# A change to a kernel

A Trainium2 kernel in raw Bass. Each change is traced through the code before it is run; then its result is given, and at the end why.

## The inputs

From the reference program:

~~~python
kernel_name = 'mk_hybrid_d1_jaxref_r8_04bc92'
~~~

The reference program's inputs, by name, type and shape:

~~~text
L0_attn_a_x: float32 [4, 1024, 128]
L0_attn_a_W_q: float32 [128, 64]
L0_attn_a_W_k: float32 [128, 64]
L0_attn_a_W_v: float32 [128, 64]
L0_attn_a_W_o: float32 [64, 128]
L0_attn_b_time_decay: float32 [128]
L0_attn_b_time_mix_k: float32 [128]
L0_attn_b_time_mix_v: float32 [128]
L0_attn_b_time_mix_r: float32 [128]
L0_attn_b_Wk: float32 [128, 128]
L0_attn_b_Wv: float32 [128, 128]
L0_attn_b_Wr: float32 [128, 128]
L0_attn_b_Wo: float32 [128, 128]
L0_ffn_router_W: float32 [128, 8]
L0_ffn_router_b: float32 [8]
L0_ffn_W1: float32 [8, 128, 512]
L0_ffn_b1: float32 [8, 512]
L0_ffn_W2: float32 [8, 512, 128]
L0_ffn_b2: float32 [8, 128]
~~~

## The kernel

This version passes the check below. Parts that the changes do not touch are left out, as marked.

~~~python
from contextlib import ExitStack
import concourse.bass as bass
from concourse import mybir
ALU = mybir.AluOpType
ACT = mybir.ActivationFunctionType
F32 = mybir.dt.float32
BF16 = mybir.dt.bfloat16
I32 = mybir.dt.int32
AX_X = mybir.AxisListType.X
P = 128
GT = 4
EPS = 1e-5
ROUND = 16582912.0
NB = 3
ND = 16
NW = 8
RW = 132
RSTD = P
MEAN = P + 1
GATE = P + 2
IDC = P + 3
NOWHERE = 65536
# ... lines 23 to 29 stand in the diff
    if n > 0:
        eng.wait_ge(sem, n)
def batch_of(batches, g):
    return next(b for b, groups in enumerate(batches) if g in groups)
def batch_ending(batches, g):
    return next((b for b, groups in enumerate(batches) if groups[-1] == g), None)
def hybrid_block(nc, x, w_q, w_k, w_v, w_o, time_decay, mix_v, mix_r, rw_v, rw_r, rw_o,
                 router_w, router_b, w1b, w2, b2, out):
    B, T, D = x.shape
    H = w_q.shape[1]
    E, _, W1C = w1b.shape
    DF = w2.shape[1]
    assert D == P and 2 * H == P
    TOK = B * T
    NT = TOK // P
    NG = NT // GT
    assert T // P // GT == 2
    assert NORM_BATCHES[-1][-1] == ROUTE_BATCHES[-1][-1] == NG - 1
    C = DF // P
    ST = NT + E - 1
    GW = GT * P
    YC = P + 1 + E
    VC = H + E
    KC = VC + H
    LASTB = len(ROUTE_BATCHES) - 1
    LASTG = NG - 1
    for b, slots in STAGES[:-1]:
        before_it = sum(n for last, n in STAGES if last < b)
        assert (before_it + slots - 1) * P < (ROUTE_BATCHES[b][-1] + 1) * GW - E * (P - 1)
    assert sum(slots for _, slots in STAGES) == ST and STAGES[-1][0] == LASTB
    CAP = TOK + P
    CAPT = CAP // P
    SPARE = E - 1
# ... lines 63 to 70 left out
    with ExitStack() as ctx:
# ... lines 72 to 77 left out
        bank0 = psum("bank0", [P, 512])
# ... lines 79 to 82 left out
        bank = [bank0, pair1[:, 0], pair1[:, 1], bank3, pair4[:, 0], pair4[:, 1], pair6[:, 0], pair6[:, 1]]
        mix_pair = [pair1, pair4]
        ident = sb("ident", [P, P])
        center = sb("center", [P, P])
        causal = sb("causal", [P, P])
        before = sb("before", [P, P], BF16)
# ... lines 89 to 114 left out
        w2s = sb("w2s", [P, E, C, D])
# ... lines 116 to 154 left out
        posb = [sb(f"posb{b}", [P, GT * len(groups) + 1, E]) for b, groups in enumerate(ROUTE_BATCHES)]
# ... lines 156 to 173 left out
        xsn = [sb(f"xsn{b}", [P, D]) for b in range(NB)]
        xsT = [sb(f"xsT{b}", [P, P]) for b in range(NB)]
        w1s = [sb(f"w1s{b}", [P, W1C]) for b in range(NW)]
        hT = [sb(f"hT{b}", [P, C, P]) for b in range(NB)]
# ... lines 178 to 187 left out
        s_w2 = sem("s_w2")
# ... lines 189 to 192 left out
        BOTH = "st1 rs1 xn xT xTe st2 rs2 lead oh pos posb place xnew lgs".split()
        AS = {n: sem(f"a_{n}") for n in BOTH + ("qkp vp rel v phi z zq kvT kv scores am upd state o oe y "
                                                "dmax rden lold lnew").split()}
# ... lines 196 to 208 left out
        s_w1 = [sem(f"s_w1_{b}") for b in range(NW)]
        s_sct = [sem(f"s_sct{b}") for b in range(ND)]
        s_xsn = sem("s_xsn")
        s_xsT = sem("s_xsT")
        s_xsTe = sem("s_xsTe")
        s_hA = sem("s_hA")
        s_hD = sem("s_hD")
# ... lines 216 to 219 left out
        s_ys = sem("s_ys")
        def stage_of_batch(b):
            return next(s for s, (last, _) in enumerate(STAGES) if b <= last)
        def stage_slots(s):
            first = sum(n for _, n in STAGES[:s])
            return range(first, first + STAGES[s][1])
        def stage_of_slot(i):
            return next(s for s in range(len(STAGES)) if i in stage_slots(s))
        def rows_of_stage(s):
            return GT * sum(len(groups) for b, groups in enumerate(ROUTE_BATCHES) if stage_of_batch(b) == s)
# ... lines 230 to 252 left out
        def _(sp):
# ... lines 254 to 261 left out
            for l in range(2):
# ... lines 263 to 272 left out
                if l == 0:
# ... lines 274 to 277 left out
                    sp.dma_start(b2b[:].rearrange("p e d -> p (e d)"),
                                 b2.rearrange("e d -> (e d)").rearrange("(o n) -> o n", o=1).to_broadcast([P, E * D])
                                 ).then_inc(s_w2, 16)
                    for e in range(E):
                        sp.dma_start(w2s[:, e], w2[e].rearrange("(c f) d -> f c d", c=C)).then_inc(s_w2, 16)
# ... lines 283 to 301 left out
        def _(pool):
            nc.gpsimd.memset(neg_half[:], -0.5)
            nc.gpsimd.memset(ident[:], 0.0)
# ... lines 305 to 307 left out
            nc.gpsimd.affine_select(out=ident[:], in_=ident[:], compare_op=ALU.not_equal, fill=1.0, base=0,
# ... lines 309 to 311 left out
            def late_constants():
# ... lines 313 to 330 left out
                for s, (_, slots) in enumerate(STAGES):
                    first = stage_slots(s)[0]
                    nc.gpsimd.iota(slot_i[:, first:first + slots], pattern=[[1, slots]], base=0,
# ... lines 334 to 351 left out
            def row_scales(S, b):
                groups = ROUTE_BATCHES[b]
# ... lines 354 to 360 left out
                p = g % 2
                pool.wait_ge(AS["z"], g + 1)
                pool.wait_ge(AS["phi"], g + 1)
                after(pool, AS["y"], g - 1)
                nc.gpsimd.tensor_tensor(op[p][0:H, :], zT[p][:], qk[p][0:H, :], ALU.mult).then_inc(AS["zq"], 1)
            def old_logits(g):
                pool.wait_ge(AS["kv"], g + 1)
                pool.wait_ge(AS["rs1"], 3 * (batch_of(NORM_BATCHES, g) + 1))
                nc.gpsimd.tensor_tensor(lold[:, tiles(g)], kv[g % 2][:, :, H:VC], per_tile(std1[:, tiles(g)], GT),
                                        ALU.mult).then_inc(AS["lold"], 1)
            def rows_ready(l, S, g):
                b = batch_of(ROUTE_BATCHES, g)
                pool.wait_ge(S["xnew"], g + 1)
                pool.wait_ge(S["rs2"], 2 * (b + 1))
                pool.wait_ge(s_gate[l], 2 * (b + 1))
                pool.wait_ge(S["place"], b + 1)
            def send_tile(l, t):
                b = batch_of(ROUTE_BATCHES, t // GT)
                pool.indirect_dma_start(sorted_rows[l], bass.IndirectOffsetOnAxis(ap=place[:, t:t + 1], axis=0),
                                        rows[:, t, :], None).then_inc(s_sent[l][stage_of_batch(b)], 16)
            def send(l, S, g, half=None):
                if half != 1:
                    rows_ready(l, S, g)
                for t in range(g * GT + (GT // 2 if half == 1 else 0), (g + 1) * GT - (GT // 2 if half == 0 else 0)):
                    send_tile(l, t)
            def scatter(l, i):
                b = i % ND
                pool.wait_ge(s_ys, l * ST + i + 1)
                pool.indirect_dma_start(x_new[l], bass.IndirectOffsetOnAxis(ap=xs[b][:, IDC:IDC + 1].bitcast(I32),
                                                                            axis=0),
                                        ys[b][:], None, bounds_check=TOK - 1, oob_is_err=False
                                        ).then_inc(s_sct[b], 16)
# ... lines 393 to 399 stand in the diff
                pool.indirect_dma_start(x_new[0], bass.IndirectOffsetOnAxis(ap=pad[:, IDC:IDC + 1].bitcast(I32), axis=0),
                                        pad[:, 0:P], None, bounds_check=TOK - 1, oob_is_err=False
                                        ).then_inc(s_sent[0][0], 16)
            scales(AS, 0)
            late_constants()
            for b in range(1, len(NORM_BATCHES) - 1):
                scales(AS, b)
            first_indirect()
            for k in range(NG + 1):
                if k == 2:
                    scales(AS, len(NORM_BATCHES) - 1)
                if (b := batch_ending(ROUTE_BATCHES, k - 3)) is not None:
                    row_scales(AS, b)
                if 0 <= k - 1 < NG:
                    z_dot_q(k - 1)
                if k - 4 >= 0:
                    send(0, AS, k - 4, 0)
                if 0 <= k - 1 < NG:
                    old_logits(k - 1)
                if k - 4 >= 0:
                    send(0, AS, k - 4, 1)
            send(0, AS, 5)
            row_scales(AS, LASTB)
            experts(0)
            for b in range(3):
                scales(BS, b)
            for k in range(NG + 1):
                if k == 1:
                    scales(BS, 3)
                    scales(BS, 4)
                if (b := batch_ending(ROUTE_BATCHES, k - 2)) is not None:
                    row_scales(BS, b)
                if k - 3 >= 0:
                    send(1, BS, k - 3)
            row_scales(BS, LASTB)
            experts(1)
        @block.scalar
        def _(act):
# ... lines 438 to 457 left out
            def evac_xT(S, g, read):
                act.wait_ge(S["xT"], g + 1)
                after(act, S[read], g - 1)
                nc.scalar.copy(xnT[g % 2][:], bank[0][:]).then_inc(S["xTe"], 1)
            def lexp(l, S, b):
                t = span(ROUTE_BATCHES[b])
# ... lines 464 to 468 left out
                nc.scalar.activation(ex[:], bank[1][:], ACT.Exp)
                nc.scalar.activation(rl[:], bank[1][:], ACT.Relu).then_inc(AS["rel"], 1)
            def evac_v(g):
                act.wait_ge(AS["vp"], g + 1)
                after(act, AS["kvT"], g - 1)
                nc.scalar.copy(vT[g % 2][:], bank[2][0:VC, :]).then_inc(AS["v"], 1)
            def evac_kv(g):
                act.wait_ge(AS["kvT"], g + 1)
                after(act, AS["o"], g - 1)
                after(act, AS["lold"], g - 1)
                nc.scalar.copy(kv[g % 2][:, :, VC:KC], bank[1][:, 0:GT * H].rearrange("p (j c) -> p j c", j=GT))
                nc.scalar.copy(kv[g % 2][:, :, 0:VC], bank[3][:, 0:GT * VC].rearrange("p (j c) -> p j c", j=GT)
                               ).then_inc(AS["kv"], 1)
            def evac_o(g):
                act.wait_ge(AS["o"], g + 1)
                after(act, AS["y"], g - 1)
                nc.scalar.copy(op[g % 2][H:P, :], bank[5][H:P, :]).then_inc(AS["oe"], 1)
            def output_weights():
                act.wait_ge(s_wc_pe, 2)
                nc.scalar.copy(woT[:], bank[3][:, 0:H]).then_inc(s_wc_act, 1)
                act.wait_ge(s_wc_pe, 3)
                nc.scalar.copy(wox[H:P, D + 1:YC], bank[3][H:P, H:H + E]).then_inc(s_wc_act, 1)
            def load_w1(l, i):
                after(act, s_rA, l * ST + i - NW + 1)
                after(act, s_rD, l * ST + i - NW + 1)
                act.wait_ge(s_etab[l], 2 * (stage_of_slot(i) + 1))
                e = act.value_load(etab[0:1, i:i + 1], min_val=0, max_val=E - 1)
                act.dma_start(w1s[i % NW][:], w1b[bass.ds(e, 1)].rearrange("o d f -> (o d) f")
                              ).then_inc(s_w1[i % NW], 16)
            def attn_slot(k):
                if k < NG:
                    phi_parts(k)
# ... lines 501 to 508 stand in the diff
                    norm(AS, k + 2)
                if k < NG:
                    evac_v(k)
                if 0 <= k - 1 < NG:
                    evac_o(k - 1)
# ... lines 514 to 521 stand in the diff
                src = mix_pair[g % 2][:].rearrange("t b (j w d) -> t b j w d", j=2, w=2)
                for i in range(2):
                    last = nc.scalar.activation(sg[:, 2 * i:2 * i + 2], src[:, i, :, 1], ACT.Tanh, scale=0.5)
                last.then_inc(BS["sig"], 1)
            def evac_x2T(g):
                act.wait_ge(BS["x2T"], g + 1)
                after(act, BS["logits"], g - 1)
                nc.scalar.copy(x2T[g % 2][:], bank[3][:]).then_inc(BS["x2Te"], 1)
            def mix_slot(k):
                if k + 1 < NG:
                    evac_xT(BS, k + 1, "mix")
                if 0 <= k - 1 < NG:
                    gates_of_mix(k - 1)
                if k + 2 < NG:
# ... lines 536 to 550 stand in the diff
                    after(act, s_hD, l * ST + i - NB + 1)
                    nc.scalar.copy(xsT[i % NB][:], bank[i % 2][:, 0:P]).then_inc(s_xsTe, 1)
                def relu(i):
                    act.wait_ge(s_hA, l * ST + i + 1)
                    after(act, s_ye, l * ST + i - NB + 1)
                    for c in range(on_act(i)):
                        last = nc.scalar.activation(hT[i % NB][:, c], bank[2 + i % 2][:, c * P:(c + 1) * P], ACT.Relu,
# ... lines 558 to 567 stand in the diff
                    if i + 1 < ST:
# ... lines 569 to 576 stand in the diff
            nc.scalar.copy(wc[:], bank[1][:, 0:3 * H + E]).then_inc(s_wc_act, 1)
            evac_xT(AS, 0, "vp")
            norm(AS, 1)
            for k in range(NG + 1):
                attn_slot(k)
                if k == 0:
                    output_weights()
                if k == 1:
                    act.wait_ge(s_wmix, 16 * 6)
                    nc.scalar.activation(edec[:], vec[:, 0:1], ACT.Exp).then_inc(s_decay, 1)
                    act.wait_ge(s_decay, 1)
                    nc.scalar.activation(decay[:], edec[:], ACT.Exp, scale=-1.0).then_inc(s_decay, 1)
            experts(0)
            norm(BS, 0)
            evac_xT(BS, 0, "mix")
            norm(BS, 1)
            for k in range(NG + 1):
                mix_slot(k)
            experts(1)
        @block.vector
        def _(dve):
            def moments(S, w, g):
                done = S[("st1", "st2")[w - 1]]
                stats = (stats1, stats2)[w - 1]
                for t in range(g * GT, (g + 1) * GT):
                    last = nc.vector.bn_stats(stats[:, t], val(t))
                last.then_inc(done, 1)
                dve.wait_ge(done, 2 * g + 1)
                for t in range(g * GT, (g + 1) * GT):
                    to = mv1[:, t] if w == 1 else rows[:, t, MEAN:MEAN + 2]
                    last = nc.vector.bn_aggr(to, stats[:, t])
                last.then_inc(done, 1)
            def first_moments(l, g):
                dve.wait_ge(s_x_in[g], 16 * (l + 1))
                moments((AS, BS)[l], 1, g)
            def choose(l, S, b, half=None):
                t = span(ROUTE_BATCHES[b])
                n = GT * len(ROUTE_BATCHES[b])
# ... lines 615 to 618 left out
                    ins.then_inc(s_route[l], 1)
                    dve.wait_ge(s_route[l], done[0])
                rev = rev8[:].unsqueeze(1).to_broadcast([P, n, E])
                if half != 1:
                    logits_of(l, S, b, t, n, step)
                if half != 0:
                    argmax_of(S, b, t, n, rev, step)
            def logits_of(l, S, b, t, n, step):
                dve.wait_ge(S["rs2"], 2 * (b + 1))
                if l == 0:
                    dve.wait_ge(AS["lold"], ROUTE_BATCHES[b][-1] + 1)
                    step(nc.vector.tensor_tensor(lsum[:, t], lnew[:, t], lold[:, t], ALU.add))
                    sums = lsum[:, t]
                elif b == LASTB:
                    dve.wait_ge(S["lnew"], 1)
                    sums = lnew[:, t]
                else:
                    dve.wait_ge(S["logits"], ROUTE_BATCHES[b][-1] + 1)
                    sums = bank[6][:, 0:n * E].rearrange("p (j e) -> p j e", e=E)
                nc.vector.tensor_tensor(ls[:, t], sums, per_tile(column(RSTD, t), n), ALU.mult
                                        ).then_inc(S["lgs"], 1)
                dve.wait_ge(S["lgs"], b + 1)
                step(nc.vector.tensor_tensor(lg[:, t], ls[:, t], rtb[:].unsqueeze(1).to_broadcast([P, n, E]),
                                             ALU.add))
                step(nc.vector.tensor_reduce(mx[:, t], lg[:, t], AX_X, ALU.max))
            def argmax_of(S, b, t, n, rev, step):
                nc.vector.tensor_tensor(ld[:, t], lg[:, t], per_tile(mx[:, t], n), ALU.subtract
                                        ).then_inc(S["lead"], 1)
                dve.wait_ge(S["lead"], b + 1)
                step(nc.vector.scalar_tensor_tensor(out=rv[:, t], in0=ld[:, t], scalar=0.0, in1=rev,
                                                    op0=ALU.is_equal, op1=ALU.mult))
                step(nc.vector.tensor_reduce(top[:, t], rv[:, t], AX_X, ALU.max))
                nc.vector.tensor_tensor(oh[:, t], rev, per_tile(top[:, t], n), ALU.is_equal).then_inc(S["oh"], 1)
# ... lines 652 to 658 stand in the diff
                                        so_far.unsqueeze(1).to_broadcast([P, n + 1, E]), ALU.add
                                        ).then_inc(S["posb"], 1)
                dve.wait_ge(S["posb"], 2 * b + 1)
                nc.vector.tensor_tensor(pick[:, t], posb[b][:, 0:n], oh[:, t], ALU.mult).then_inc(S["posb"], 1)
                dve.wait_ge(s_le[l], b + 1)
                nc.vector.tensor_reduce(sm[:, t], le[:, t], AX_X, ALU.add).then_inc(s_gate[l], 1)
                dve.wait_ge(S["posb"], 2 * b + 2)
                with nc.allow_low_precision(reason="whole numbers below 2**24"):
                    nc.vector.tensor_reduce(place[:, t], pick[:, t], AX_X, ALU.add).then_inc(S["place"], 1)
                dve.wait_ge(s_gate[l], 2 * b + 1)
                nc.vector.reciprocal(column(GATE, t), sm[:, t]).then_inc(s_gate[l], 1)
                if b == LASTB:
                    nc.vector.tensor_copy(ends[:], posb[b][0:1, n]).then_inc(s_ends[l], 1)
            outs = pair6[:, :, 0:2 * YC].rearrange("p b (j c) -> p b j c", c=YC)
            def by_bank(a):
                return a.rearrange("p (b j) -> p b j", b=2)
            def denominators(g):
                t = tiles(g)
                dve.wait_ge(AS["y"], g + 1)
                nc.vector.tensor_scalar(by_bank(dmax[:, t]), outs[:, :, :, D], 1e-6, None, ALU.max
                                        ).then_inc(AS["dmax"], 1)
                dve.wait_ge(AS["dmax"], g + 1)
                nc.vector.reciprocal(rden[:, t], dmax[:, t]).then_inc(AS["rden"], 1)
            def add_attention(g):
                t = tiles(g)
                dve.wait_ge(AS["rden"], g + 1)
                nc.vector.tensor_tensor(lnew[:, t].rearrange("p (b j) e -> p b j e", b=2), outs[:, :, :, D + 1:YC],
                                        by_bank(rden[:, t]).unsqueeze(3).to_broadcast([P, 2, 2, E]), ALU.mult
                                        ).then_inc(AS["lnew"], 1)
                for j in range(GT):
                    v = val(g * GT + j)
                    last = nc.vector.scalar_tensor_tensor(out=v, in0=outs[:, j // 2, j % 2, 0:D],
                                                          scalar=rden[:, g * GT + j:g * GT + j + 1], in1=v,
# ... lines 692 to 721 left out
            def last_attn_slot():
                denominators(LASTG - 1)
                mask_scores(LASTG)
                slot_table(0, 0, (0, 1, 2))
                add_state(LASTG)
                placed(0, AS, LASTB - 2)
                add_attention(LASTG - 1)
                choose(0, AS, LASTB - 1)
            def attn_slot(k):
# ... lines 731 to 736 left out
                if (b := batch_ending(ROUTE_BATCHES, k - 4)) is not None and b < LASTB - 1:
# ... lines 738 to 742 left out
                if (b := batch_ending(ROUTE_BATCHES, k - 3)) is not None and b < LASTB:
                    choose(0, AS, b)
                if 0 <= k - 2 < NG:
                    dve.wait_ge(AS["xnew"], k - 1)
                    moments(AS, 2, k - 2)
# ... lines 748 to 774 left out
            def mix_slot(k):
# ... lines 776 to 779 left out
                if (b := batch_ending(ROUTE_BATCHES, k - 3)) is not None and b < LASTB:
                    placed(1, BS, b)
                if k == NG - 1:
                    slot_table(1, 0, (0, 1, 2))
                if (b := batch_ending(ROUTE_BATCHES, k - 2)) is not None and b < LASTB:
                    choose(1, BS, b)
                if 0 <= k - 1 < LASTG - 1:
                    dve.wait_ge(BS["xnew"], k)
                    moments(BS, 2, k - 1)
# ... lines 789 to 793 left out
            def keep_logits():
                t = span(ROUTE_BATCHES[LASTB])
                dve.wait_ge(BS["logits"], NG)
                nc.vector.tensor_copy(lnew[:, t], bank[6][:, 0:GT * len(ROUTE_BATCHES[LASTB]) * E].rearrange(
# ... lines 798 to 802 left out
            def slot_table(l, s, parts):
                n = [sum(TABLE_STEPS) * s + (0, 2, 5)[s] + sum(TABLE_STEPS[:parts[0]])]
                final = s == len(STAGES) - 1
                b, count = STAGES[s]
                where = stage_slots(s)
                i = slice(where[0], where[0] + count)
# ... lines 809 to 812 left out
                def per_slot(a):
                    return a.unsqueeze(1).to_broadcast([1, count, E])
                if 0 in parts:
                    so_far = posb[b][0:1, GT * len(ROUTE_BATCHES[b])]
# ... lines 817 to 825 left out
                if 1 in parts:
                    nc.vector.tensor_tensor(past[:, i], slot_i[:, i].unsqueeze(2).to_broadcast([1, count, E]),
# ... lines 828 to 839 left out
                if 3 in parts:
                    step(nc.vector.tensor_scalar(cover[:, s, 1:E + 1], cumt[:, s], float(count), None, ALU.min))
# ... lines 842 to 863 left out
                last.then_inc(s_setup_dve, 1)
            def experts(l):
                def norm_rows(i):
                    b = i % ND
                    dve.wait_ge(s_xs[b], dmas(l, i, ND))
                    after(dve, s_xsT, l * ST + i - NB + 1)
                    nc.vector.tensor_scalar(xsn[i % NB][:], xs[b][:, 0:D], xs[b][:, MEAN:MEAN + 1],
                                            xs[b][:, RSTD:RSTD + 1], ALU.subtract, ALU.mult).then_inc(s_xsn, 1)
                def hidden(i):
                    b = i % ND
                    e = dve.value_load(etab[0:1, i:i + 1], min_val=0, max_val=E - 1)
                    dve.wait_ge(s_xsn, l * ST + i + 1)
                    nc.vector.scalar_tensor_tensor(out=xs[b][:, 0:D],
                                                   in0=b2b[:, bass.ds(e, 1), :].rearrange("p o d -> p (o d)"),
                                                   scalar=xs[b][:, GATE:GATE + 1], in1=xs[b][:, 0:D],
                                                   op0=ALU.mult, op1=ALU.add).then_inc(s_pre, 1)
                    dve.wait_ge(s_hD, l * ST + i + 1)
                    after(dve, s_ye, l * ST + i - NB + 1)
                    for c in range(on_act(i), C):
                        f = (c - on_act(i)) * P
                        last = nc.vector.tensor_scalar(hT[i % NB][:, c], bank[4 + i % 2][:, f:f + P],
                                                       w1s[i % NW][:, DF + c:DF + c + 1], 0.0, ALU.add,
                                                       ALU.max)
                    last.then_inc(s_rD, 1)
                def add_y(i):
                    b = i % ND
                    dve.wait_ge(s_ye, l * ST + i + 1)
                    dve.wait_ge(s_pre, l * ST + i + 1)
                    after(dve, s_sct[b], dmas(l, i, ND) - 16)
                    nc.vector.scalar_tensor_tensor(out=ys[b][:], in0=bank[6 + i % 2][:, 0:P],
                                                   scalar=xs[b][:, GATE:GATE + 1], in1=xs[b][:, 0:D],
                                                   op0=ALU.mult, op1=ALU.add).then_inc(s_ys, 1)
# ... lines 896 to 913 stand in the diff
                    if i + 1 < ST:
# ... lines 915 to 931 stand in the diff
            nc.vector.memset(wox[:], 0.0).then_inc(s_zeroed, 1)
            dve.wait_ge(s_zeroed, 1)
            nc.vector.memset(wox[0:H, D:D + 1], 1.0).then_inc(s_zeroed, 1)
            nc.vector.memset(sc[0][:, 0:1], 0.0)
            nc.vector.memset(gone[:], 0.0)
            nc.vector.memset(cover[:], 0.0)
            for g in range(6):
                first_moments(0, g)
            dve.wait_ge(s_const, 2)
            whole_tiles()
            dve.wait_ge(s_rtb, 16)
            for k in range(NG):
                attn_slot(k)
            last_attn_slot()
            experts(0)
            for g in range(3):
                first_moments(1, g)
            dve.wait_ge(s_decay, 2)
            scan_mix(0)
            first_moments(1, 3)
            for k in range(NG + 1):
                mix_slot(k)
            experts(1)
        @block.tensor
        def _(pe):
            def weights():
                pe.wait_ge(s_const, 1)
                pe.wait_ge(s_wattn, 16 * 4)
                nc.tensor.matmul(bank[1][:, 0:3 * H + E], center[:], wraw[:], start=True, stop=True
                                 ).then_inc(s_wc_pe, 1)
            def output_weights():
                pe.wait_ge(s_wo, 16 * 2)
                nc.tensor.transpose(bank[3][:, 0:H], wo_lo[:], ident[0:H, 0:H]).then_inc(s_wc_pe, 1)
# ... lines 965 to 967 left out
            def transpose_x(S, g):
                pe.wait_ge(S["xn"], g + 1)
                after(pe, S["xTe"], g)
                for j in range(GT):
                    last = nc.tensor.transpose(bank[0][:, j * P:(j + 1) * P], xn[g % 2][:, j], ident[:])
                last.then_inc(S["xT"], 1)
            def count(S, b, to):
                t = span(ROUTE_BATCHES[b])
                n = GT * len(ROUTE_BATCHES[b])
                pe.wait_ge(S["oh"], b + 1)
                after(pe, S["posb"], 2 * b - 1)
                nc.tensor.matmul(to[:, 0:n * E], before[:], oh[:, t].rearrange("p j e -> p (j e)"), start=True,
                                 stop=False, skip_group_check=True)
                for j in range(n):
                    o = oh[:, t.start + j:t.start + j + 1].to_broadcast([P, n - j, E])
                    last = nc.tensor.matmul(to[:, E * (j + 1):E * (n + 1)].rearrange("p (i e) -> p i e", e=E),
                                            ones_bf[:], o, start=False, stop=(j == n - 1), skip_group_check=True)
                last.then_inc(S["pos"], 1)
# ... lines 986 to 993 left out
            def project_v(g):
                after(pe, AS["v"], g)
                counted = [b for b, groups in enumerate(ROUTE_BATCHES) if groups[-1] + 4 <= g]
                after(pe, AS["posb"], 2 * len(counted) - 1)
# ... lines 998 to 1008 left out
            def turn_kv(g):
# ... lines 1010 to 1014 left out
                for j in range(GT):
                    t = slice(j * P, (j + 1) * P)
                    nc.tensor.transpose(bank[1][:, j * H:(j + 1) * H], qk[p][H:P, t], ident[H:P, H:P])
                for j in range(GT):
                    t = slice(j * P, (j + 1) * P)
                    last = nc.tensor.transpose(bank[3][:, j * VC:(j + 1) * VC], vT[p][:, t], ident[0:VC, 0:VC])
# ... lines 1021 to 1027 left out
                    last = nc.tensor.matmul(bank[5][0:H, H * j:H * n].rearrange("v (i k) -> v i k", k=H),
                                            kv[p][:, j, 0:H], kv[p][:, j:j + 1, VC:KC].to_broadcast([P, n - j, H]),
                                            start=(j == 0), stop=(j == n - 1))
                last.then_inc(AS["upd"], 1)
            def read_intra(g):
                p = g % 2
                pe.wait_ge(AS["am"], g + 1)
                after(pe, AS["oe"], g)
                for j in range(GT):
                    t = slice(j * P, (j + 1) * P)
                    nc.tensor.matmul(bank[5][H:P, t], kv[p][:, j, VC:KC], am[:, j], start=(j == 0), stop=False,
                                     skip_group_check=True)
            def read_inter(g):
                p = g % 2
                pe.wait_ge(AS["state"], g + 1)
                for j in range(GT):
                    if p == 0 and j == 0:
                        continue
                    t = slice(j * P, (j + 1) * P)
                    before_t = state[p][:, j - 1] if j > 0 else state[0][:, GT - 1]
                    last = nc.tensor.matmul(bank[5][H:P, t], before_t, qk[p][0:H, t], start=False,
                                            stop=(j == GT - 1), skip_group_check=True)
                last.then_inc(AS["o"], 1)
            def project_out(g):
                p = g % 2
                pe.wait_ge(AS["oe"], g + 1)
                pe.wait_ge(AS["zq"], g + 1)
                after(pe, AS["xnew"], g)
                after(pe, AS["lnew"], g)
                if g == 0:
                    pe.wait_ge(s_setup_dve, 3)
                    pe.wait_ge(s_wc_act, 3)
                for j in range(GT):
# ... lines 1061 to 1066 stand in the diff
                if (b := batch_ending(ROUTE_BATCHES, k - 4)) is not None and b < LASTB - 1:
                    pe.wait_ge(AS["v"], k)
                    count(AS, b, bank[2])
                if 0 <= k - 2 < NG:
                    project_out(k - 2)
                if 0 <= k - 1 < NG:
                    score(k - 1)
                    turn_kv(k - 1)
                if k + 1 < NG:
                    transpose_x(AS, k + 1)
                if 0 <= k - 1 < NG:
                    updates(k - 1)
                    read_intra(k - 1)
                if k < NG:
                    project_v(k)
# ... lines 1082 to 1089 stand in the diff
                pe.wait_ge(BS["xTe"], g + 1)
                after(pe, BS["vm"], g - 1)
                for j in range(GT):
                    t = slice(j * P, (j + 1) * P)
                    o = mix_pair[p][:, j // 2, 2 * P * (j % 2):2 * P * (j % 2 + 1)]
                    nc.tensor.matmul(o, xnT[p][:, t], wx[:].rearrange("p w d -> p (w d)"), start=True, stop=False)
                    last = nc.tensor.matmul(o, sc[p][:, t], wp[:].rearrange("p w d -> p (w d)"), start=False,
                                            stop=True)
                last.then_inc(BS["mix"], 1)
            def transpose_x2(g):
                pe.wait_ge(BS["xnew"], g + 1)
                after(pe, BS["x2Te"], g)
                for j in range(GT):
                    last = nc.tensor.transpose(bank[3][:, j * P:(j + 1) * P], val(g * GT + j), ident[:])
                last.then_inc(BS["x2T"], 1)
            def logits(g):
                b = batch_of(ROUTE_BATCHES, g)
                first = (g - ROUTE_BATCHES[b][0]) * GT
                pe.wait_ge(BS["x2Te"], g + 1)
                after(pe, BS["lgs"], b)
                for j in range(GT):
                    last = nc.tensor.matmul(bank[6][:, E * (first + j):E * (first + j + 1)],
                                            x2T[g % 2][:, j * P:(j + 1) * P], wc[:, 3 * H:3 * H + E],
                                            start=True, stop=True)
                last.then_inc(BS["logits"], 1)
            def mix_slot(k):
                if k + 1 < NG:
                    transpose_x(BS, k + 1)
                if k == NG:
                    logits(k - 2)
                if (b := batch_ending(ROUTE_BATCHES, k - 3)) is not None and b < LASTB:
                    count(BS, b, bank[7])
                if 0 <= k - 2 < LASTG - 1:
                    logits(k - 2)
                if k < NG:
                    mix(k)
                if 0 <= k - 1 < LASTG:
                    transpose_x2(k - 1)
            def setup_transposes():
                pe.wait_ge(s_wmix, 16 * 6)
                nc.tensor.transpose(bank[7][:, 0:P], rwo[:], ident[:])
                nc.tensor.transpose(bank[7][:, P:2 * P], rwr[:], ident[:]).then_inc(s_setup_pe, 1)
            def setup_product():
                pe.wait_ge(s_setup_dve, 1)
                nc.tensor.matmul(bank[6][:, 0:P], rwv[:], rwoT[:], start=True, stop=True).then_inc(s_setup_pe, 1)
            def experts(l):
                S = (AS, BS)[l]
                def turn(i):
                    pe.wait_ge(s_xsn, l * ST + i + 1)
                    after(pe, s_xsTe, l * ST + i - 1)
                    nc.tensor.transpose(bank[i % 2][:, 0:P], xsn[i % NB][:], ident[:]).then_inc(s_xsT, 1)
                def first(i):
                    pe.wait_ge(s_xsTe, l * ST + i + 1)
                    pe.wait_ge(s_w1[i % NW], dmas(l, i, NW))
                    for half, ready, used in ((0, s_hA, s_rA), (1, s_hD, s_rD)):
                        after(pe, used, l * ST + i - 1)
                        first_c, n = ((0, on_act(i)), (on_act(i), C - on_act(i)))[half]
                        for c in range(n):
                            f = (first_c + c) * P
                            mm = nc.tensor.matmul(bank[2 + 2 * half + i % 2][:, c * P:(c + 1) * P],
                                                  w1s[i % NW][:, f:f + P], xsT[i % NB][:], start=True, stop=True)
                        mm.then_inc(ready, 1)
                def second(i):
                    pe.wait_ge(s_etab[l], 2 * stage_of_slot(i) + 1)
                    e = pe.value_load(etab[0:1, i:i + 1], min_val=0, max_val=E - 1)
# ... lines 1155 to 1194 stand in the diff
            pe.wait_ge(s_zeroed, 2)
            for k in range(NG + 1):
                attn_slot(k)
                if k == 0:
                    output_weights()
                    setup_transposes()
                if k == 1:
                    setup_product()
            experts(0)
            keep_clock(8)
            pe.wait_ge(s_x_in[0], 32)
            keep_clock(2)
            pe.wait_ge(BS["rs1"], 1)
            keep_clock(2)
            transpose_x(BS, 0)
            for k in range(NG + 1):
                mix_slot(k)
            keep_clock(2)
            experts(1)
_INS = ['L0_attn_a_x', 'L0_attn_a_W_q', 'L0_attn_a_W_k', 'L0_attn_a_W_v', 'L0_attn_a_W_o',
        'L0_attn_b_time_decay', 'L0_attn_b_time_mix_v', 'L0_attn_b_time_mix_r',
        'L0_attn_b_Wv', 'L0_attn_b_Wr', 'L0_attn_b_Wo',
        'L0_ffn_router_W', 'L0_ffn_router_b', 'L0_ffn_W1_b1', 'L0_ffn_W2', 'L0_ffn_b2']
def kernel(**inputs):
    import numpy as _np
    import concourse.bacc as _bacc
    from concourse import mybir as _mybir
    from concourse.bass_utils import run_bass_kernel_spmd as _run
    nc = _bacc.Bacc("TRN2", target_bir_lowering=False, num_devices=1)
    arrays, args = {}, []
    w1, b1 = _np.asarray(inputs['L0_ffn_W1']), _np.asarray(inputs['L0_ffn_b1'])
    by_chunk = b1.reshape(b1.shape[0], -1, P).transpose(0, 2, 1)
    inputs = dict(inputs, L0_ffn_W1_b1=_np.concatenate([w1, by_chunk], axis=2))
# ... lines 1228 to 1235 left out
~~~

## The check

Each version is built for the chip and then run in the instruction-level simulator with its race detector on. The run must end, and the outputs must be finite and agree with the reference within bounds. A version can fail by a data race, a semaphore race, a deadlock, NaN or inf, wrong values, a read of memory that it has not written, or a refusal by the build. The simulator fills memory that was never written with NaN and refuses most reads of bytes that still belong to an earlier tile.

## Change 1, to the kernel above

~~~diff
--- before.py
+++ after.py
@@ -23,7 +23,7 @@
 NORM_BATCHES = [[0], [1], [2, 3], [4, 5], [6, 7]]
 ROUTE_BATCHES = [[0], [1], [2], [3], [4], [5], [6, 7]]
 STAGES = [(3, 9), (5, 8), (6, 22)]
-CHOOSE_AT, COUNT_AT, TABLE_AT = 2, 4, 5
+CHOOSE_AT, COUNT_AT, PLACE_AT, TABLE_AT = 2, 4, 4, 5
 TABLE_STEPS = (3, 1, 2)
 WIDE = 13
 def after(eng, sem, n):
@@ -393,7 +393,7 @@
             def experts(l):
                 for i in range(ST):
                     scatter(l, i)
-                    if i == COUNT_AT - 1:
+                    if i == PLACE_AT:
                         for g in ROUTE_BATCHES[LASTB]:
                             send(l, (AS, BS)[l], g)
             def first_indirect():
@@ -501,8 +501,7 @@
                 if 0 <= k - 1 < NG:
                     evac_kv(k - 1)
                 if k == NG:
-                    for i in range(NW // 4):
-                        load_w1(0, i)
+                    load_w1(0, 0)
                 if k + 1 < NG:
                     evac_xT(AS, k + 1, "vp")
                 if k + 2 < NG:
@@ -514,8 +513,7 @@
                 if (b := batch_ending(ROUTE_BATCHES, k - 3)) is not None and b < LASTB:
                     lexp(0, AS, b)
                 if k == NG:
-                    for i in range(NW // 4, NW // 2):
-                        load_w1(0, i)
+                    load_w1(0, 1)
             def gates_of_mix(g):
                 act.wait_ge(BS["mix"], g + 1)
                 after(act, BS["vm"], g)
@@ -536,15 +534,13 @@
                     norm(BS, k + 2)
                 if k == NG:
                     lexp(1, BS, LASTB - 1)
-                    for i in range(NW // 4):
-                        load_w1(1, i)
+                    load_w1(1, 0)
                 if 0 <= k - 1 < NG:
                     evac_x2T(k - 1)
                 if (b := batch_ending(ROUTE_BATCHES, k - 2)) is not None and b < LASTB - 1:
                     lexp(1, BS, b)
                 if k == NG:
-                    for i in range(NW // 4, NW // 2):
-                        load_w1(1, i)
+                    load_w1(1, 1)
             def experts(l):
                 def evac_xs(i):
                     act.wait_ge(s_xsT, l * ST + i + 1)
@@ -558,10 +554,10 @@
                                                     bias=w1s[i % NW][:, DF + c:DF + c + 1])
                     last.then_inc(s_rA, 1)
                 evac_xs(0)
+                load_w1(l, 2)
+                relu(0)
+                load_w1(l, 3)
                 evac_xs(1)
-                relu(0)
-                for i in range(NW // 2, NW - 2):
-                    load_w1(l, i)
                 for i in range(ST):
                     if i + 2 < ST:
                         evac_xs(i + 2)
@@ -569,8 +565,8 @@
                         relu(i + 1)
                     if i == CHOOSE_AT + 1:
                         lexp(l, (AS, BS)[l], LASTB)
-                    if i - 2 + NW < ST:
-                        load_w1(l, i - 2 + NW)
+                    for j in ((4, 5), (6,), (7,))[i] if i < 3 else range(i + 5, min(i + 6, ST)):
+                        load_w1(l, j)
             fetch_table(ACT.Exp)
             norm(AS, 0)
             act.wait_ge(s_wc_pe, 1)
@@ -652,7 +648,7 @@
             def placed(l, S, b):
                 t = span(ROUTE_BATCHES[b])
                 n = GT * len(ROUTE_BATCHES[b])
-                counts = bank[6][:, P:] if b == LASTB else (bank[2], bank[7])[l]
+                counts = bank[COUNT_AT % 2][:, P:] if b == LASTB else (bank[2], bank[7])[l]
                 dve.wait_ge(S["pos"], b + 1)
                 so_far = cap8[:] if b == 0 else posb[b - 1][:, GT * len(ROUTE_BATCHES[b - 1])]
                 nc.vector.tensor_tensor(posb[b][:], counts[:, 0:(n + 1) * E].rearrange("p (j e) -> p j e", e=E),
@@ -896,18 +892,18 @@
                 S = (AS, BS)[l]
                 final = len(STAGES) - 1
                 dve.wait_ge(s_w2, 16 * (1 + E))
-                for i in range(3):
-                    norm_rows(i)
+                norm_rows(0)
                 if l == 0:
                     placed(0, AS, LASTB - 1)
                     denominators(LASTG)
                     add_attention(LASTG)
                 else:
                     keep_logits()
+                norm_rows(1)
                 hidden(0)
                 dve.wait_ge(S["xnew"], NG)
-                for g in ROUTE_BATCHES[LASTB]:
-                    moments(S, 2, g)
+                moments(S, 2, LASTG - 1)
+                norm_rows(2)
                 for i in range(ST):
                     if i + 3 < ST:
                         norm_rows(i + 3)
@@ -915,17 +911,17 @@
                         hidden(i + 1)
                     add_y(i)
                     if i == 0:
+                        moments(S, 2, LASTG)
                         slot_table(l, 0, (3,))
-                        slot_table(l, 1, (0,))
                     if i == 1:
-                        slot_table(l, 1, (1, 2))
-                    if i == TABLE_AT - 1:
+                        slot_table(l, 1, (0, 1, 2))
+                    if i == TABLE_AT - 2:
                         slot_table(l, 1, (3,))
                     if i == CHOOSE_AT:
                         choose(l, S, LASTB, 0)
                     if i == CHOOSE_AT + 1:
                         choose(l, S, LASTB, 1)
-                    if i == COUNT_AT - 1:
+                    if i == PLACE_AT:
                         placed(l, S, LASTB)
                     if TABLE_AT <= i < TABLE_AT + 3:
                         slot_table(l, final, (i - TABLE_AT,))
@@ -1061,6 +1057,9 @@
                     last = nc.tensor.matmul(bank[6 + j // 2][:, YC * (j % 2):YC * (j % 2 + 1)],
                                             op[p][:, j * P:(j + 1) * P], wox[:], start=True, stop=True)
                 last.then_inc(AS["y"], 1)
+            def keep_clock(n):
+                for _ in range(n):
+                    nc.tensor.matmul(bank[0][:], ident[:], w2s[:, 0].rearrange("f c d -> f (c d)"), start=True, stop=True)
             def attn_slot(k):
                 if k < NG:
                     project_qk(k)
@@ -1082,8 +1081,10 @@
                 if 0 <= k - 1 < NG:
                     read_inter(k - 1)
                 if k == NG:
+                    pe.wait_ge(s_w2, 16 * (1 + E))
+                    keep_clock(2)
+                    count(AS, LASTB - 1, bank[2])
                     project_out(LASTG)
-                    count(AS, LASTB - 1, bank[2])
             def mix(g):
                 p = g % 2
                 pe.wait_ge(BS["scan"], g + 1)
@@ -1155,40 +1156,32 @@
                     pe.wait_ge(s_rA, l * ST + i + 1)
                     pe.wait_ge(s_rD, l * ST + i + 1)
                     after(pe, s_ys, l * ST + i - 1)
-                    if i == COUNT_AT:
-                        pe.wait_ge(S["posb"], 2 * LASTB + 1)
                     for c in range(C):
                         mm = nc.tensor.matmul(bank[6 + i % 2][:, 0:P], hT[i % NB][:, c],
                                               w2s[:, bass.ds(e, 1), c, :].rearrange("p o d -> p (o d)"),
                                               start=(c == 0), stop=(c == C - 1))
                     mm.then_inc(s_ye, 1)
-                pe.wait_ge(s_w2, 16 * (1 + E))
-                assert COUNT_AT % 2 == 0
                 if l == 1:
                     transpose_x2(LASTG)
                 turn(0)
-                turn(1)
                 if l == 1:
                     logits(LASTG)
                 pe.wait_ge(S["posb"], 2 * (LASTB - 1) + 1)
                 first(0)
+                turn(1)
                 if l == 0:
                     pe.wait_ge(AS["xnew"], NG)
                     pe.wait_ge(AS["lnew"], NG)
                 else:
                     pe.wait_ge(BS["lnew"], 1)
                 for i in range(ST):
-                    if i == COUNT_AT:
-                        after(pe, s_ys, l * ST + i - 1)
-                        count(S, LASTB, bank[6][:, P:])
                     if i + 2 < ST:
                         turn(i + 2)
                     if i + 1 < ST:
                         first(i + 1)
+                    if i == COUNT_AT:
+                        count(S, LASTB, bank[i % 2][:, P:])
                     second(i)
-            def keep_clock(n):
-                for _ in range(n):
-                    nc.tensor.matmul(bank[0][:], ident[:], w2s[:, 0].rearrange("f c d -> f (c d)"), start=True, stop=True)
             weights()
             transpose_x(AS, 0)
             pe.wait_ge(s_const, 2)
~~~

### Trace

1. Hunks in order.
- Constants: `PLACE_AT = 4` added.
- Pool `experts`: the last batch's `send` moves from after `scatter(3)` to after `scatter(4)`; `place`, `posb`, `s_ys`, `s_sent`.
- ACT `attn_slot`, `mix_slot`: early `load_w1` calls shrink from slots 0..3 to slots 0 and 1; `w1s`, `s_w1`, `s_etab`.
- ACT `experts` prologue: `evac_xs(0)`, load 2, `relu(0)`, load 3, `evac_xs(1)`; new load schedule in the loop.
- DVE `placed`: last counts read from `bank[0][:, P:]`, not `bank[6][:, P:]`.
- DVE `experts`: `norm_rows(1)`, `norm_rows(2)` and the two `moments` spread out; `slot_table` parts moved; `placed(LASTB)` at i = 4.
- PE: `keep_clock` moved up; at k = NG a wait on `s_w2`, two matmuls into `bank[0]`, and `count` ahead of `project_out(7)`.
- PE `experts`: the `posb` wait in `second(4)` and the `s_w2` wait removed; `turn(1)` after `first(0)`; the last `count` writes `bank[0][:, P:]` after `first(5)`.

2. Sizes. The batches end at group 7, so NG = 8, NT = 32; ST = 9 + 8 + 22 = 39 gives E = 8. LASTB = 6, n = 8. The count writes 72 columns, 128..199 of bank 0, inside the 512.

3. Weight loads. Order per layer: 0, 1, 2, 3, then (4, 5), 6, 7 at i = 0, 1, 2, then i + 5 for i = 3..33, i.e. 8..38. Each slot loads once. At i = 3, l = 0, load 8 reuses `w1s[0]` and needs `s_rA`, `s_rD` >= 1, both from slot 0's readers. At l = 1, load 5 needs 39 + 5 − 7 = 37, the readers of layer 0's slot 36; buffer 5 was last used by slot 37 (37 % 8 = 5), which needs 38. Correction follows.

4. That count is real: 39 % 8 = 7, so the rule is off by one across layers, in unchanged code. Load (1, j) comes after ACT's `gates_of_mix` and `evac_x2T` waits, which follow PE and DVE work that is behind layer 0's `second(38)` with its waits on `s_rA`, `s_rD` = 39. The gap is covered there. Can a late load stall PE? `first(4)` at PE trip 3 needs load 4, issued at the end of ACT trip 0, which needs only `turn(2)` and `first(1)`. No cycle.

5. Prologue cycle? PE: `turn(0)`, `posb` >= 11, `first(0)`, `turn(1)`, `xnew` >= 8. DVE: `norm_rows(0)`, `placed(5)`, `denominators(7)`, `add_attention(7)`, `norm_rows(1)`, `hidden(0)`. `placed(5)` needs `pos` >= 6 from the `count` at k = NG; `denominators(7)` needs `y` >= 8, also from k = NG. `hidden(0)` needs `first(0)`, which needs `evac_xs(0)` and load 0. ACT's `relu(0)` needs `first(0)`; `evac_xs(1)` needs `turn(1)`, which needs `norm_rows(1)`, issued before `hidden(0)`. `norm_rows(2)` has `after(dve, s_xsT, 0)`, no wait at l = 0. Every wait is met by earlier work.

6. `keep_clock(2)` at k = NG writes all of `bank[0]`. Its last reader is `evac_xT(AS, 7)`, raising `xTe` to 8. `project_qk(7)` and `project_v(7)` consume `xnT[1]` earlier on PE; the waits of `project_qk` are left out. `w2s` is covered by `pe.wait_ge(s_w2, 16 * (1 + E))` just before, which also stands in for the removed wait in `experts`.

7. `count(AS, 5, bank[2])` ahead of `project_out(7)`. It needs `oh` >= 6, from `choose(0, AS, LASTB - 1)` in `last_attn_slot`, which follows `add_attention(6)` and needs only `y` >= 7. ACT's last reader of bank 2 before the count, `evac_v(7)`, precedes `evac_o(7)`, but the `oe` >= 8 wait of `project_out(7)` now comes after the count. `turn_kv(7)` reads `vT[1]` earlier in the same slot; its waits are left out. `after(pe, posb, 9)` covers `placed(4)`.

8. The last count against ACT on bank 0. PE trip 4: `turn(6)` writes `bank[0][:, 0:128]` and raises `s_xsT` to 7; then `first(5)`; then `count` writes `bank[0][:, 128:200]`. ACT's `evac_xs(6)` does `act.wait_ge(s_xsT, 7)` and then `nc.scalar.copy(xsT[0][:], bank[0][:, 0:P])`, raising `s_xsTe` to 7. Does PE wait for that copy before the count? `first(5)` waits `s_xsTe` >= 6 (`evac_xs(5)`, bank 1), `s_w1`, and `s_rA`, `s_rD` >= 4. `s_rA` = 4 comes from `relu(3)` in ACT trip 2, before `evac_xs(6)` in ACT trip 4. `count` waits `oh` >= 7 and `posb` >= 11. `oh` = 7 comes from `choose(l, S, LASTB, 1)` at DVE trip 3, after `hidden(4)` and `add_y(3)`; those need `first(4)` and `second(3)`, hence `s_rA` >= 4 and `s_xsTe` >= 5 at most. No wait reaches `s_xsTe` = 7. In the other direction the copy waits for `s_xsT` = 7 and `s_hD` >= 4, both before the count. The matmul write and the ScalarE read of bank 0, all 128 partitions, are unordered. The Trainium skill, "PSUM — Partial Sum Buffer", states that two engines on one bank and quadrant at once collide, even at disjoint columns.

9. The reader of the counts against PE and ACT. DVE trip 4: `norm_rows(7)`, `hidden(5)`, `add_y(4)`, `placed(6)` reading `bank[0][:, 128:200]`. PE trip 6 runs `turn(8)` into `bank[0][:, 0:128]`, waiting `s_xsn` >= 9. `norm_rows(8)` is issued at DVE trip 5, after `placed(6)`, which contains `dve.wait_ge(S["posb"], 13)` behind the read. That pair is ordered. `evac_xs(6)` against that read: `add_y(4)` needs `second(4)`, which needs `s_rA` >= 5, `relu(4)` of ACT trip 3, still before `evac_xs(6)`. A second unordered pair on bank 0 remains, ScalarE read against VectorE read.

10. Removed `posb` wait in `second(4)`. It guarded bank 6 against the count reader, which no longer reads bank 6; `after(pe, s_ys, ...)` stays for `add_y(2)`.

11. DVE order. `moments(7)` at trip 0 precedes `choose` at trip 2, with `st2` counted in group order (6 then 7). Who issues `row_scales(LASTB)`? Pool, before `experts`, so before `scatter(0)`; it needs `moments(7)`, which follows `add_y(0)` and does not depend on a scatter unless `norm_rows(3)` does through `s_xs`, whose loader is left out. `lexp(6)` at ACT trip 3 needs `lead` = 7 from DVE trip 3; `placed(6)` at trip 4 needs `s_le` = 7, met. Load 9 at ACT trip 4 needs `s_etab` >= 4, stage 1's table; parts 0..2 run at DVE trip 1 and part 3 at trip 3, with the increments left out. Pool's `send` after `scatter(4)` needs `place` = 7 from DVE trip 4, which does not need the send. No cycle shows in the printed lines.

12. Weighing. No deadlock, build refusal or unwritten read follows from the printed lines. The fault that does follow is step 8: the last `count` writes bank 0 while `evac_xs(6)` may read it, with no semaphore chain either way, on every schedule, first in layer 0 at trip 4. Step 9's read pair comes just after. The bytes are disjoint, so values would stay right if the detector tracked only addresses, which leaves some room for a pass. The forecast is a PSUM bank conflict reported as a data race.

Verdict before the run: it fails with a data race (chance of passing: 17 in 100).

### Result

The version failed with a data race.

~~~text
PsumBankConflict: PSUM bank conflict (core 0): Activation READ(bank0) and the earlier PE WRITE(bank0) both use PSUM bank 0, partitions 0-31, and nothing orders them: the earlier instruction is PE instruction #358 and engine Activation is only synchronized with PE instructions through #345.
Prior Instruction I-8485 :  PE Matmult out=[dt.float32@bank0_set+192:[[512, 128], [1, 8]]] in=[dt.bfloat16@oh_set+248:[[256, 128], [1, 8]], dt.bfloat16@ones_bf_set:[[128, 128], [1, 128]]] start_tensor_calc=False stop_tensor_calc=True tile_size=(128, 128) tile_position=(0, 0)  update:S[a_pos]++1
Current Instruction I-2693 : ACT TensorCopy wait:S[s_hD]>=4 out=[dt.float32@xsT0_set:[[128, 128], [1, 128]]] in=[dt.float32@bank0_set:[[512, 128], [1, 128]]]  update:S[s_xsTe]++1
~~~

## Trying a fix

Step 8 found this: PE #358, writing eight columns at `bank0` offset 192, is the last count's final product, and the Activation copy waiting `s_hD` >= 4 is `evac_xs(6)`. The count needs `s_xsTe` >= 7 first; that also orders step 9's read pair in both layers.

~~~diff
--- before.py
+++ after.py
@@ -1181,4 +1181,5 @@
                         first(i + 1)
                     if i == COUNT_AT:
+                        pe.wait_ge(s_xsTe, l * ST + i + 3)
                         count(S, LASTB, bank[i % 2][:, P:])
                     second(i)
~~~

The wait puts `evac_xs(6)` before the count, and `pos` carries that order to `placed(6)`. `turn(8)` still waits behind the counts' reader through `s_xsn`. No cycle: `evac_xs(6)` needs `turn(6)`, `s_hD` >= 4 and ACT trip 3, whose `lexp` needs only `second(3)`. The next `s_xsTe` increment needs `turn(7)`, later on PE. Left-out lines, and layer 1, which the stopped run may not have reached, are the remaining risk; passing is likely. Chance of passing: 86 in 100.

The patched version passed the check.

The run confirms that the count behind `evac_xs(6)` passes in both layers; the patched version was not run on a chip. The patch cures the fault and keeps every moved line. It gives up overlap: the count and `second(4)` now wait for ACT's copy. The forecast's "needs only `second(3)`" is false: `lexp` also needs `dve.wait_ge(S["rs2"], 2 * (b + 1))`, 14, and `hidden(4)`; neither waits for the count.

## Why change 1 failed

The rule comes from the Trainium skill, "PSUM — Partial Sum Buffer": two engines that access one bank and quadrant at once collide, even on disjoint columns. A chip would be harmed when the two overlap: an error status and possibly wrong data in the reader (not run).

In the original kernel the count went to bank 6, behind `after(pe, s_ys, l * ST + i - 1)`, with a `posb` wait before `second(4)`.

The trace in hindsight. The forecast was right. Step 8 decided it and holds; step 3's mismatch of 37 against 38 recounts correctly. The result settles step 12's doubt: the detector tracks banks, not only addresses. Step 9's second pair, `placed(6)` against `evac_xs(6)` on bank 0, was not reported in the failing run; in the patched version the wait and `pos` order it. Steps 6, 7 and 11 rested partly on left-out lines; the patched version keeps those places unchanged, and the check raises nothing there. Step 7 overlooked a printed wait: at k = 8, `pe.wait_ge(AS["v"], k)` ahead of the count of batch 4 already puts `evac_v(7)` before both counts into bank 2. Its "needs only `y` >= 7" is false too: ahead of `oh` = 6 the Vector engine also waits for `rs2` >= 12 and `lold` >= 6 in `logits_of`, and for `pos` >= 5 in `placed(4)`. The count that raises `pos` to 5 stands earlier in the same slot on PE, so step 7's order is not upset.

To carry over. When a matmul output is moved into spare columns of a PSUM bank that a rotating buffer also uses, list every other engine's access to that bank in the same 32-partition quadrants that can fall at the same time, and require an order in one direction, by semaphores and each engine's own queue; disjoint columns do not separate them, while different quadrants do.
